# A change to a kernel

A Trainium2 kernel in raw Bass for eight cores. Each change is traced through the code before it is run; then its result is given, and at the end why.

## The inputs

From the reference program:

~~~python
kernel_name = 'mk_hybrid_d1_jaxref_r8_25d5ce'
~~~

The reference program's inputs, by name, type and shape, before any split over the cores:

~~~text
L0_attn_a_x: float32 [2, 1024, 128]
L0_attn_a_w_qkv: float32 [8, 16, 48]
L0_attn_a_w_proj: float32 [8, 16, 16]
L0_attn_a_b_proj: float32 [128]
L0_attn_b_ln1_g: float32 [128]
L0_attn_b_ln1_b: float32 [128]
L0_attn_b_w_qkv: float32 [128, 384]
L0_attn_b_b_qkv: float32 [384]
L0_attn_b_w_out: float32 [128, 128]
L0_attn_b_b_out: float32 [128]
L0_attn_b_ln2_g: float32 [128]
L0_attn_b_ln2_b: float32 [128]
L0_attn_b_w1: float32 [128, 512]
L0_attn_b_b1: float32 [512]
L0_attn_b_w2: float32 [512, 128]
L0_attn_b_b2: float32 [128]
L0_ffn_router_w: float32 [8, 128]
L0_ffn_w1: float32 [8, 512, 128]
L0_ffn_b1: float32 [8, 512]
L0_ffn_w2: float32 [8, 128, 512]
L0_ffn_b2: float32 [8, 128]
~~~

## The kernel

This version passes the check below. Parts that the changes do not touch are left out, as marked.

~~~python
from contextlib import ExitStack
import numpy as np
import concourse.bass as bass
from concourse import mybir
F32 = mybir.dt.float32
F32R = mybir.dt.float32r
BF16 = mybir.dt.bfloat16
ALU = mybir.AluOpType
ACT = mybir.ActivationFunctionType
AX = mybir.AxisListType.X
P = 128
B, N, CORES = 2, 1024, 8
OWN = B * N // CORES
BK = 64
TQ = OWN + BK
NT = N // P
H, D = 16, 8
SCALE = float(D) ** -0.5
EPS = 1e-5
PAIRS, QUADS = H // 2, H // 4
E, FF = 8, 512
LATE_EXPERTS = 2
FC = FF // P
WINDOWS = OWN // BK
K_PARTS = (0, 0, 0, 1, 1, 2)
Q_PARTS = (0, 1, 2, 0, 1, 0)
NR = len(K_PARTS)
PAIR_ROWS = 2 * D
STACK = NR * PAIR_ROWS
MAX_PARTS = 2
MAXROWS = slice(STACK, STACK + MAX_PARTS)
OWN_AT = BK
COLS0 = ((0, OWN_AT, P), (1, OWN_AT + P, P), (2, 0, BK))
# ... lines 34 to 40 stand in the diff
LN1G, LN1B, LN2G, LN2B, BQ, BKC, B1C = 0, 1, 2, 3, 4, 5, 6
STEPS = NT
ON_CHIP = 4
THROUGH_DRAM = ((ON_CHIP, PAIRS),)
STACKS_IN = 16 * 6
MAX_AT = ((1, 4, 7, 11, 14), (2, 4, 8, 12, 14))
TURN_AT = (12, 11)
VALUES_AT = ((0, 5, 8, 12), (3, 6, 10, 11))
NORM_AT = 15
AHEAD_OF = ((1, 3), (1, 4), (2, 0), (2, 1), (2, 2))
FIRST_PAIR = {2: [("max", 1, 2)], 3: [("v", 0)], 4: [("max", 1, 3)], 6: [("max", 1, 4)], 8: [("v", 1)],
# ... lines 52 to 74 left out
AHEAD = [("max", 0, 0), ("max", 0, 1), ("all_k", 1), ("all_q",), ("less_k", 1, 0), ("less_k", 1, 1), ("max", 0, 2),
         ("less_q", 1), ("less_k", 2, 0), ("less_k", 2, 1), ("max", 0, 3), ("less_q", 2), ("max", 0, 4),
         ("stack",), ("turn", 0), ("max", 1, 0), ("max", 1, 1)]
MAIN = AHEAD + [x for p in range(PAIRS) for i in range(2 * STEPS) for x in extras(p, i)]
SLOTTED = [x for x in MAIN if x[0] in ("max", "turn", "norm", "kstack", "qstack")]
# ... lines 80 to 83 left out
def offsets(sizes):
    at, found = 0, {}
    for name, n in sizes.items():
        found[name] = (at, at + n)
        at += n
    return found, at
def build(nc, dram, out):
    with ExitStack() as ctx:
        def sb(name, shape, dt=F32, stack=ctx):
            return stack.enter_context(nc.sbuf_tensor(name, shape, dt))
        sems = {}
        def S(name):
            if name not in sems:
                sems[name] = ctx.enter_context(nc.semaphore(name))
            return sems[name]
        def packed(name, sizes, dt):
            found, total = offsets(sizes)
            whole = sb(name, [P, total], dt)
            return whole, {k: whole[:, a:b] for k, (a, b) in found.items()}
        first, c1 = packed("first", FIRST, F32)
        later, c2 = packed("later", LATER, F32)
        halves, c3 = packed("halves", HALVES, BF16)
        second, c4 = packed("second", SECOND, F32)
        selects, c5 = packed("selects", SELECTS, BF16)
# ... lines 108 to 114 stand in the diff
        identb, less = c3["identb"], c3["less"]
        lessk, lessq = (c3[k].rearrange("p (s m) -> p s m", s=2) for k in ("lessk", "lessq"))
        selk, selq = (c3[k].rearrange("p (s m) -> p s m", s=3) for k in ("selk", "selq"))
        SELK, SELQ = ({1: first_sel} | {p: c5[f"{name}{p}"].rearrange("p (s m) -> p s m", s=3) for p in range(2, ON_CHIP)}
                      for name, first_sel in (("selk", selk), ("selq", selq)))
        causal = c3["causal"]
        tri = c3["tri"].rearrange("p (a b) -> p a b", a=E)
        b2 = sb("b2", [E, P])
        X = sb("X", [P, NT, P])
        XN = sb("XN", [P, NT, P])
        HN = sb("HN", [P, 3, P])
        rs = sb("rs", [P, 3, H])
# ... lines 127 to 133 left out
        hbk = sb("hbk", [P, 1])
        hbv = sb("hbv", [P, P])
        warmth = sb("warmth", [P, 512], BF16)
        XT = sb("XT", [P, N])
# ... lines 138 to 140 left out
        with ExitStack() as one:
            KA = sb("KA", [P, PAIRS, N], BF16, one)
            QZ = sb("QZ", [P, PAIRS, 2, TQ], BF16, one)
            QH = sb("QH", [P, PAIRS, 2, BK], BF16, one)
            Vs = sb("Vs", [P, NT, H, D + 1], F32, one)
# ... lines 146 to 156 left out
        with ExitStack() as two:
            XH = sb("XH", [P, TQ], F32R, two)
            XL = sb("XL", [P, TQ], F32R, two)
            CB = sb("CB", [P, E, TQ], F32, two)
            L = sb("L", [P, 3, E], F32, two)
            beats = sb("beats", [P, 3, E, E], BF16, two)
            ties = sb("ties", [P, 3, E, E], BF16, two)
            rank = sb("rank", [P, 3, E], F32, two)
            lmax = sb("lmax", [P, 3], F32, two)
            apart = sb("apart", [P, 3], F32, two)
            ratios = sb("ratios", [P, 3], F32, two)
            comb = sb("comb", [P, 3, E], F32, two)
            cres = sb("cres", [P, 3, E], F32, two)
            combT = sb("combT", [E, TQ], F32, two)
            yw = [sb(f"yw{j}", [P, TQ], F32, two) for j in range(2)]
            acc = sb("acc", [P, TQ], F32, two)
            with ExitStack() as hidden:
# ... lines 174 to 183 stand in the diff
            OTb = sb("OTb", [P, 2, QUADS, P], F32, two)
            Gb = sb("Gb", [P, FC, OWN], F32, two)
        ps = ctx.enter_context(nc.psum_tensor("ps", [P, 8, 512], F32))
        SB, OB, MB = (0, 1, 2), 3, (4, 6)
        LAST = (6, 5, 7)
        BACK = (0, 6, 3)
        UB, YB, CBB, TB = (0, 1, 2, 3), (4, 5, 6, 7), 6, 7
        REST = slice(ON_CHIP * PAIR_ROWS, P)
        kst = nc.dram_tensor("kst", (3, PAIR_ROWS, PAIRS - ON_CHIP, N), BF16, kind="Internal").ap()
        qst = nc.dram_tensor("qst", (3, PAIR_ROWS, PAIRS - ON_CHIP, 2 * TQ), BF16, kind="Internal").ap()
        block = ctx.enter_context(nc.Block())
        LATE_TURNS = 2 * WINDOWS - 2
        WITH_HALO, ALONE = ((0, P), (1, P), (2, BK)), ((0, P), (1, P))
        NORM_TILES = dict(na=tuple((t, P) for t in range(NT)), n0=WITH_HALO, nb=WITH_HALO,
                          nb2=ALONE, n1=ALONE)
        norm_at, tiles_before = {}, 0
        for tag, tiles in NORM_TILES.items():
# ... lines 201 to 209 left out
        def norm_apply(ve, tag, x, dst, i, rstd_count):
            t, n = NORM_TILES[tag][i]
            ve.wait_ge(S("norm_rstd"), rstd_count)
            nc.vector.tensor_scalar(dst[0:n, t, :], x[0:n, t, :], mv[0:n, t, 0:1], rstd[0:n, t:t + 1],
                                    ALU.subtract, ALU.mult).then_inc(S(f"{tag}_normed"), 1)
        def of_x(t, n):
            return X[0:n, t, :]
        SUMS = dict(n0=(2, 4, 1), nb=(0, 1, 2), nb2=(0, 1), n1=(4, 5))
        def sums(tag):
            return lambda t, n: ps[0:n, SUMS[tag][t], 0:P]
        def put_residual(tag, src, t, n):
            nc.tensor.matmul(sums(tag)(t, n), ident[0:n, 0:n], src[0:n, t, :], start=True, stop=False, skip_group_check=True)
# ... lines 222 to 225 left out
        RSTD_AT = dict(na=0, n0=2, nb=3, nb2=5, n1=6)
# ... lines 227 to 237 left out
        def norm_guard(ve, lo, hi, moments, to, scale, eps):
            ve.wait_ge(S("norm_moments"), moments)
            nc.vector.tensor_scalar(to[:, lo:hi], mv[:, lo:hi, 1], scale, eps, ALU.mult, ALU.add).then_inc(S("norm_guarded"), 1)
# ... lines 241 to 243 left out
        def keep_warm(n, bank=5):
            for _ in range(n):
                nc.tensor.matmul(ps[:, bank, :], warmth[:, 0:P], warmth[:, :], start=True, stop=True)
        def turn(pe, src, cols, bank, normed):
            for i, (t, at, n) in enumerate(cols):
                pe.wait_ge(S(normed), i + 1)
                last = nc.tensor.transpose(ps[:, bank, at:at + n], src[0:n, t, :], ident[0:n, 0:n])
# ... lines 251 to 261 left out
        class Mixture:
            def __init__(self, m, number, cols, residual, normed, warm):
                self.m, self.r, self.cols, self.residual, self.normed, self.warm = m, number, cols, residual, normed, warm
                self.n = sum(n for _, _, n in cols)
# ... lines 266 to 270 left out
            def tensor(self, pe):
                n, e0 = self.n, self.e0
                def up(e):
                    for f in range(FC):
                        w = slice(f * P, (f + 1) * P)
                        if e:
                            pe.wait_ge(S("gelu_out"), FC * (e0 + e - 1) + f + 1)
# ... lines 278 to 283 left out
                        if (e, f) == COMBINE_AT:
                            pe.wait_ge(self.sem("weights"), 1)
                            for t, at, k in self.cols:
                                last = nc.tensor.transpose(ps[0:E, TB, at:at + k], comb[0:k, t, :], ident[0:k, 0:k])
                            last.then_inc(self.sem("combT_full"), 1)
                def down(e):
# ... lines 290 to 294 left out
                    def product(f, a, g, k):
                        return nc.tensor.matmul(y, a[:, e, 1, f * P:(f + 1) * P], g[e % 2][:, f, 0:n],
                                                start=(f == 0 and k == 0), stop=(f == FC - 1 and k == 2))
# ... lines 298 to 316 left out
                pe.wait_ge(S(self.residual), len(self.cols))
                for t, at, k in self.cols:
                    last = nc.tensor.transpose(ps[:, YB[0], at:at + k], X[0:k, t, :], ident[0:k, 0:k])
                last.then_inc(S("residual_turned"), 1)
                keep_warm(*self.warm)
                for i, (t, at, k) in enumerate(self.cols):
                    pe.wait_ge(S(self.normed), i + 1)
                    for bank in (CBB, TB):
                        last = nc.tensor.transpose(ps[:, bank, at:at + k], XN[0:k, t, :], ident[0:k, 0:k])
# ... lines 326 to 328 left out
                for t, at, k in self.cols:
                    last = nc.tensor.matmul(ps[0:k, CBB, t * E:(t + 1) * E], XT[:, at:at + k], rw, start=True, stop=True)
# ... lines 331 to 342 left out
                pe.wait_ge(S("gelu_out"), FC * (e0 + E))
                pe.wait_ge(self.sem("acc"), E - 1)
                for t, at, k in self.cols:
                    nc.tensor.matmul(sums("nb")(t, k), acc[:, at:at + k], ident, start=True, stop=False, skip_group_check=True)
                pe.wait_ge(S("y_weighed"), e0 + E)
                for t, at, k in self.cols:
                    nc.tensor.matmul(sums("nb")(t, k), yw[(E - 1) % 2][:, at:at + k], ident, start=False, stop=True,
                                     skip_group_check=True).then_inc(self.sem("y_turned"), 1)
            def scalar(self, act):
# ... lines 352 to 356 left out
                def gelu(e, f):
                    act.wait_ge(S("up_done"), FC * (e0 + e) + f + 1)
                    if e >= 2 and f == 0:
                        act.wait_ge(S("g_low"), 2 * (e0 + e) - 2)
                    nc.scalar.activation(G[e % 2][:, f, 0:n], ps[:, UB[f], 0:n], ACT.Gelu,
                                         bias=b1e[:, e, f:f + 1]).then_inc(S("gelu_out"), 1)
                def high(e, half):
                    f = 2 * half
                    act.wait_ge(S("gelu_out"), FC * (e0 + e) + f + 2)
# ... lines 366 to 369 left out
                for e in range(E):
                    for f in range(FC):
# ... lines 372 to 378 left out
            def vector(self, ve):
                n, e0 = self.n, self.e0
                ve.wait_ge(self.sem("turned"), 1)
                nc.vector.tensor_copy(XT[:, 0:n], ps[:, CBB, 0:n]).then_inc(self.sem("xt"), 1)
                ve.wait_ge(self.sem("xt"), 1)
                ve.wait_ge(self.sem("xh"), 1)
                nc.vector.tensor_tensor(XL[:, 0:n], XT[:, 0:n], XH[:, 0:n], ALU.subtract).then_inc(self.sem("xl"), 1)
                def high(e):
                    if e >= 2:
                        ve.wait_ge(S("down_done"), e0 + e - 1)
                    ve.wait_ge(S("gelu_out"), FC * (e0 + e) + 2)
                    nc.vector.tensor_copy(GH[e % 2][:, 0:2, 0:n], G[e % 2][:, 0:2, 0:n]).then_inc(S("g_high_first"), 1)
                def low(e, half):
                    f = slice(2 * half, 2 * half + 2)
# ... lines 393 to 402 left out
                def weigh(e):
# ... lines 404 to 407 left out
                    nc.vector.tensor_tensor(yw[e % 2][:, 0:n], ps[:, YB[e % len(YB)], 0:n], CB[:, e, 0:n], ALU.mult)\
# ... lines 409 to 412 left out
                for e in range(2, E):
# ... lines 414 to 418 left out
                    if e == 2:
                        ve.wait_ge(self.sem("bias_full"), 1)
                        ve.wait_ge(self.sem("xh"), 1)
                        nc.vector.tensor_tensor(acc[:, 0:n], acc[:, 0:n], ps[:, CBB, 0:n], ALU.add).then_inc(self.sem("acc0"), 1)
# ... lines 423 to 427 left out
            def route(self, ve, first_half, second_half):
# ... lines 429 to 434 left out
                nt = len(self.cols)
                ve.wait_ge(S("l_clear"), 1)
                ve.wait_ge(self.sem("logits"), 1)
                for t, _, k in self.cols:
# ... lines 439 to 441 left out
                mine = l.unsqueeze(3).broadcast_to([P, nt, E, E])
                theirs = l.unsqueeze(2).broadcast_to([P, nt, E, E])
                ve.wait_ge(done, filled)
                tied = step(nc.vector.tensor_tensor(tie, theirs, mine, ALU.is_equal))
                highest = step(nc.vector.tensor_reduce(lmax[:, 0:nt], l, AX, ALU.max))
                beaten = step(nc.vector.tensor_tensor(beat, theirs, mine, ALU.is_gt))
                ve.wait_ge(done, tied)
                lower = step(nc.vector.tensor_tensor(tie, tie, tri.unsqueeze(1).broadcast_to([P, nt, E, E]), ALU.mult))
                ve.wait_ge(done, highest)
                step(nc.vector.tensor_tensor(cres[:, 0:nt, :], l,
                                             lmax[:, 0:nt].unsqueeze(2).broadcast_to([P, nt, E]), ALU.subtract))
                ve.wait_ge(done, lower)
                beaten = step(nc.vector.tensor_tensor(beat, beat, tie, ALU.add))
                first_half[0]()
                ve.wait_ge(done, beaten)
                ranked = step(nc.vector.tensor_reduce(rank[:, 0:nt, :], beat, AX, ALU.add))
# ... lines 458 to 460 left out
                chosen = step(nc.vector.scalar_tensor_tensor(c, r, 1.0, cres[:, 0:nt, :], ALU.is_equal, ALU.mult))
                ve.wait_ge(done, chosen)
                apart_at = step(nc.vector.tensor_reduce(apart[:, 0:nt], c, AX, ALU.add))
# ... lines 464 to 467 left out
                total = step(nc.vector.tensor_scalar(lmax[:, 0:nt], ratio, 1.0, None, ALU.add))
                second = step(nc.vector.scalar_tensor_tensor(c, r, 1.0, ratio.unsqueeze(2).broadcast_to([P, nt, E]),
                                                             ALU.is_equal, ALU.mult))
# ... lines 471 to 473 left out
                both = step(nc.vector.scalar_tensor_tensor(c, r, 0.0, c, ALU.is_equal, ALU.add))
                ve.wait_ge(done, inverse)
                ve.wait_ge(done, both)
                nc.vector.tensor_tensor(c, c, lmax[:, 0:nt].unsqueeze(2).broadcast_to([P, nt, E]), ALU.mult)\
                  .then_inc(self.sem("weights"), 1)
            def sync(self, sp):
# ... lines 480 to 483 left out
                sp.dma_start(CB[:, :, 0:self.n], combs.unsqueeze(0).broadcast_to([P, E, self.n])).then_inc(self.sem("cb_in"), 16)
            def gpsimd(self, g):
                n, nt = self.n, len(self.cols)
# ... lines 487 to 490 left out
                for e in range(E - 1):
# ... lines 492 to 494 left out
                    nc.gpsimd.tensor_tensor(acc[:, 0:n], acc[:, 0:n], yw[e % 2][:, 0:n], ALU.add).then_inc(self.sem("acc"), 1)
# ... lines 496 to 498 left out
        def _(sp):
# ... lines 500 to 516 left out
            for a, b in THROUGH_DRAM:
                row = 0
                for part, groups in ((0, 3), (1, 2), (2, 1)):
                    rows = PAIR_ROWS * groups
                    sp.dma_start(KA[row:row + rows, a:b, :].rearrange("r a t -> r (a t)"),
                                 kst[part, :, a - ON_CHIP:b - ON_CHIP, :].rearrange("q a t -> q (a t)").unsqueeze(0)
                                 .broadcast_to([groups, PAIR_ROWS, (b - a) * N])).then_inc(S(f"stacks_in{a}"), 16)
# ... lines 524 to 545 left out
        def _(g):
            nc.gpsimd.memset(mhalf[:, :], -0.5).then_inc(S("consts_set"), 1)
            nc.gpsimd.memset(euler[:, :], float(np.e)).then_inc(S("consts_set"), 1)
# ... lines 549 to 551 left out
            nc.gpsimd.memset(Vs[:, :, :, D:D + 1], 1.0).then_inc(S("vs_set"), 1)
            def split_weights(e):
                g.wait_ge(S(f"w_in{e % 2}"), 16 * (e // 2 + 1))
                for i in range(4):
                    c = (slice(None), i // 2, slice(256 * (i % 2), 256 * (i % 2) + 256))
# ... lines 557 to 560 left out
            g.wait_ge(S("later_in"), 16)
            g.wait_ge(S("vs_set"), 1)
            nc.gpsimd.tensor_tensor(hbk[:, :], colb[:, BKC:BKC + 1], hm[:, 0:1], ALU.mult).then_inc(S("hbk_set"), 1)
            nc.gpsimd.tensor_scalar(hbv[:, :], bvb, hm[:, 1:2], None, ALU.mult).then_inc(S("hbv_set"), 1)
            for t, n in ((0, P), (1, P), (2, BK)):
                nc.gpsimd.tensor_tensor(X[0:n, t, :], X[0:n, t, :], bpa[0:n, :], ALU.add).then_inc(S("x_biased"), 1)
            for e in range(E - LATE_EXPERTS):
                split_weights(e)
            norm_power(g, 0, 3, RSTD_AT["n0"] + 1, rstd)
            nc.gpsimd.memset(L[:, :, :], 0.0).then_inc(S("l_clear"), 1)
            mix0.gpsimd(g)
# ... lines 572 to 585 stand in the diff
                v = Vb[:, w0:w1, :, 0:D]
                nc.gpsimd.tensor_tensor(v, v, bias.rearrange("p (h d) -> p h d", h=H).unsqueeze(1)
                                        .broadcast_to([P, w1 - w0, H, D]), ALU.add).then_inc(S("vb_out"), 1)
            g.wait_ge(S("m0_x"), 2)
            g.wait_ge(S("norm_rstd"), RSTD_AT["nb"] + 2)
            for t, n in ALONE:
                nc.gpsimd.tensor_scalar(XN[0:n, t, :], X[0:n, t, :], mv[0:n, t, 0:1], rstd[0:n, t:t + 1],
                                        ALU.subtract, ALU.mult).then_inc(S("nb_normed"), 1)
            g.wait_ge(S("nb_normed"), 2)
            nc.gpsimd.tensor_tensor(XN[:, 0:2, :], XN[:, 0:2, :], bob.unsqueeze(1).broadcast_to([P, 2, P]),
                                    ALU.add).then_inc(S("xn_biased"), 1)
            norm_power(g, 0, 2, RSTD_AT["nb2"] + 1, rstd)
            g.wait_ge(S("nb2_normed"), 2)
            nc.gpsimd.tensor_tensor(XN[:, 0:2, :], XN[:, 0:2, :], b2b.unsqueeze(1).broadcast_to([P, 2, P]),
                                    ALU.add).then_inc(S("xn_biased"), 1)
            g.wait_ge(S("xn_biased"), 2)
            nc.gpsimd.tensor_tensor(X[:, 0:2, :], X[:, 0:2, :], XN[:, 0:2, :], ALU.add).then_inc(S("x_plus"), 1)
# ... lines 603 to 605 left out
        def _(act):
            act.wait_ge(S("first_in"), 16)
            nc.scalar.activation(wq0, wq0, ACT.Copy, scale=SCALE).then_inc(S("wq0_scaled"), 1)
            act.wait_ge(S("second_in"), 16)
            nc.scalar.activation(wq, wq, ACT.Copy, scale=SCALE).then_inc(S("wq_scaled"), 1)
            act.wait_ge(S("na_turned"), 1)
            nc.scalar.activation(XT[:, 0:512], ps[:, 0, :], ACT.Copy).then_inc(S("xt_first"), 1)
            for stage in range(3):
                for i in range(2):
                    c = slice(512 * i, 512 * i + 512)
# ... lines 616 to 640 left out
            def v_out(i):
                act.wait_ge(S("vs_set"), 1)
                act.wait_ge(S("a_v"), i + 1)
                nc.scalar.activation(Vs[:, 4 * i:4 * i + 4, :, 0:D].rearrange("p m h d -> p (m h) d"),
                                     ps[:, OB, :].rearrange("p (m d) -> p m d", d=D), ACT.Copy).then_inc(S("v_out"), 1)
            def turned(p):
# ... lines 647 to 650 left out
                nc.scalar.activation(QZ[MAXROWS, p, :, 0:BK],
# ... lines 652 to 679 left out
            for t, at, n in COLS0:
                act.wait_ge(S("pv_done"), STEPS * QUADS)
                nc.scalar.activation(OT[:, QUADS - 1, at:at + n], ps[:, OB, at:at + n], ACT.Copy).then_inc(S("o_out"), 1)
            for t, at, n in COLS0:
                act.wait_ge(S("o_back"), t + 1)
                nc.scalar.activation(XT[:, at:at + n], ps[:, BACK[t], 0:n], ACT.Copy).then_inc(S("o_xt"), 1)
            nc.scalar.activation(warm[:, :], mhalf[:, 0:1], ACT.Gelu)
            copy_sums(act, "n0", X, "x1")
            mix0.scalar(act)
            nc.scalar.activation(warm[:, :], mhalf[:, 0:1], ACT.Exp)
            copy_sums(act, "nb", X, "m0_x")
            act.wait_ge(S("b_turned"), 1)
            nc.scalar.activation(XT[:, 0:TQ], ps[:, TB, 0:TQ], ACT.Identity, bias=colb[:, LN1B:LN1B + 1],
# ... lines 693 to 704 stand in the diff
            def b_pt(u):
                act.wait_ge(S("b_pturned"), u + 1)
                if u >= 4:
                    act.wait_ge(S("b_pv"), u - 3)
                nc.scalar.activation(PT[u % 4][:, :, :], ps[:, 4 + u % 2, :].rearrange("p (a n) -> p a n", a=4),
                                     ACT.Copy).then_inc(S("b_pt"), 1)
            def b_xt(t):
                act.wait_ge(S("ob_back"), t + 1)
                nc.scalar.activation(XT[:, t * P:(t + 1) * P], ps[:, 2 + t, 0:P], ACT.Copy).then_inc(S("ob_xt"), 1)
            def b_out(u):
                act.wait_ge(S("b_pv"), u + 1)
                w, i = u // 2, u % 2
                at = BK * (w % 2)
                nc.scalar.activation(OTb[:, w // 2, 2 * i:2 * i + 2, at:at + BK],
                                     ps[:, 6 + i, 0:2 * BK].rearrange("p (q n) -> p q n", q=2),
# ... lines 720 to 723 left out
            for w0, w1, scale in ((0, 1, hm[:, 1:2]), (1, WINDOWS, 1.0)):
                nc.scalar.activation(Vb[:, w0:w1, :, 0:D].rearrange("p w h d -> p (w h) d"),
                                     ps[:, 6, w0 * P:w1 * P].rearrange("p (m d) -> p m d", d=D), ACT.Copy,
                                     scale=scale).then_inc(S("vb_scaled"), 1)
            b_exp(1)
            for u in range(2 * WINDOWS):
                if u < LATE_TURNS:
                    b_pt(u)
                if u + 2 < 2 * WINDOWS:
# ... lines 733 to 735 left out
            b_out(2 * WINDOWS - 1)
# ... lines 737 to 741 left out
            nc.scalar.activation(XT[:, 0:OWN], ps[:, TB, 0:OWN], ACT.Identity, bias=colb[:, LN2B:LN2B + 1],
                                 scale=colb[:, LN2G:LN2G + 1]).then_inc(S("b2_xt"), 1)
            for f in range(FC):
                act.wait_ge(S("mlp_up"), f + 1)
                nc.scalar.activation(Gb[:, f, :], ps[:, f, 0:OWN], ACT.Gelu, bias=colb[:, B1C + f:B1C + f + 1])\
# ... lines 747 to 753 left out
        def _(ve):
# ... lines 755 to 769 left out
            nc.vector.tensor_copy(XT[:, 512:1024], ps[:, 1, :]).then_inc(S("xt_second"), 1)
# ... lines 771 to 775 left out
            def gather_halo(a, b):
                nc.vector.tensor_copy(QH[0:STACK, a:b, :, :], QZ[0:STACK, a:b, :, 0:BK]).then_inc(S("qh_out"), 1)
# ... lines 778 to 789 left out
            def head_norm(q, bank):
                ve.wait_ge(S("o_turned"), q + 1)
                for t0, t1, n in ((0, 2, P), (2, 3, BK)):
                    o = ps[0:n, bank, t0 * P:t1 * P].rearrange("p (t h c) -> p t h c", t=t1 - t0, h=4)
                    r = rs[0:n, t0:t1, 4 * q:4 * q + 4]
                    nc.vector.reciprocal(r, o[:, :, :, D]).then_inc(S("rs_ready"), 1)
                for i, (t0, t1, n) in enumerate(((0, 2, P), (2, 3, BK))):
# ... lines 797 to 799 left out
                    nc.vector.tensor_tensor(
                        HN[0:n, t0:t1, 32 * q:32 * q + 32].rearrange("p t (h d) -> p t h d", h=4), o[:, :, :, 0:D],
                        r.unsqueeze(3).broadcast_to([n, t1 - t0, 4, D]), ALU.mult).then_inc(S("o_normed"), 1)
            seen = 0
            for item in SLOTTED:
                bank = MB[slot_of(item)]
                if item[0] == "max":
# ... lines 807 to 818 left out
                    nc.vector.tensor_reduce(mx[:, p % 2, c:c + 1], ps[:, bank:bank + 2, :].rearrange("p a n -> p (a n)"),
                                            AX, ALU.max, negate=True).then_inc(S("max_done"), 1)
# ... lines 821 to 833 left out
            for t, _, n in COLS0:
                ve.wait_ge(S("o_turned"), QUADS + t)
                nc.vector.reciprocal(rs[0:n, t, 4 * QUADS - 4:4 * QUADS],
                                     ps[0:n, LAST[t], 0:P].rearrange("p (h c) -> p h c", h=4)[:, :, D]).then_inc(S("rs_ready"), 1)
            for t, _, n in COLS0:
                ve.wait_ge(S("rs_ready"), 2 * QUADS - 1 + t)
                nc.vector.tensor_tensor(
                    HN[0:n, t, P - 32:P].rearrange("p (h d) -> p h d", h=4),
                    ps[0:n, LAST[t], 0:P].rearrange("p (h c) -> p h c", h=4)[:, :, 0:D],
                    rs[0:n, t, 4 * QUADS - 4:4 * QUADS].unsqueeze(2).broadcast_to([n, 4, D]), ALU.mult).then_inc(S("o_normed"), 1)
            norm_vector(ve, "n0", X, XN, "a_projected", "x1")
            mix0.vector(ve)
            for i in range(3):
                ve.wait_ge(S("m0_y_turned"), i + 1)
                norm_moments(ve, "nb", sums("nb"), i)
            for i in range(3):
                norm_aggregate(ve, "nb", i)
            norm_guard(ve, 0, 3, norm_at["nb"] + 3, rstd2, 1.0 + EPS, EPS * EPS)
            norm_guard(ve, 0, 3, norm_at["nb"] + 3, rstd, 1.0, EPS)
            ve.wait_ge(S("norm_rstd"), RSTD_AT["nb"] + 1)
            for t, n in WITH_HALO:
                ve.wait_ge(S("m0_x"), t + 1)
# ... lines 856 to 881 stand in the diff
                nc.vector.reciprocal(rs[:, t, :], o[:, :, D]).then_inc(S("b_inverse"), 1)
                ve.wait_ge(S("b_inverse"), t + 1)
                nc.vector.tensor_tensor(HN[:, t, :].rearrange("p (h d) -> p h d", h=H), o[:, :, 0:D],
                                        rs[:, t, :].unsqueeze(2).broadcast_to([P, H, D]), ALU.mult).then_inc(S("ob_normed"), 1)
            def b_pt(u):
                ve.wait_ge(S("b_pturned"), u + 1)
                ve.wait_ge(S("b_pv"), u - 3)
                nc.vector.tensor_copy(PT[u % 4][:, :, :], ps[:, 4 + u % 2, :].rearrange("p (a n) -> p a n", a=4))\
                  .then_inc(S("b_pt_late"), 1)
            for u in range(2 * WINDOWS):
                b_max(u)
                b_shift(u)
            for t, u in enumerate(range(LATE_TURNS, 2 * WINDOWS)):
# ... lines 895 to 900 left out
        def _(pe):
# ... lines 902 to 908 left out
            halo_and_rest = ps[:, 0:2, :].rearrange("p b n -> p (b n)")[:, 0:2 * TQ].rearrange("p (a n) -> p a n", a=2)[:, :, 0:BK]
            nc.tensor.transpose(halo_and_rest, XN[:, 2, :], ident)
            nc.tensor.transpose(ps[:, 0, TQ + BK:512], XN[:, 3, :], ident).then_inc(S("na_turned"), 1)
# ... lines 912 to 915 left out
            def first_of_k(i):
                pe.wait_ge(S(("xt_first", "xt_second")[i]), 1)
                nc.tensor.matmul(ps[0:STACK, 2 + i, :], wk0, XT[:, 512 * i:512 * i + 512], start=True, stop=True)\
                  .then_inc(S("k0_ready"), 1)
            def first_of_q(j):
                pe.wait_ge(S("wq0_scaled"), 1)
                nc.tensor.matmul(ps[0:STACK, 4 + j, 0:TQ], wq0[:, j, :], XT[:, 0:TQ], start=True, stop=True).then_inc(S("q0_ready"), 1)
            def less_k0(stage, i):
                pe.wait_ge(S("k0_copied"), 2 * (stage - 1) + i + 1)
                nc.tensor.matmul(ps[0:STACK, 2 + i, :], lessk[0:STACK, stage - 1, :],
                                 first_k[0:STACK, stage - 1, 512 * i:512 * i + 512],
                                 start=False, stop=True, skip_group_check=True).then_inc(S("k0_ready"), 1)
            def less_q0(stage, j):
                pe.wait_ge(S("q0_copied"), 2 * (stage - 1) + j + 1)
                nc.tensor.matmul(ps[0:STACK, 4 + j, 0:TQ], lessq[0:STACK, stage - 1, :], first_q[0:STACK, stage - 1, j, :],
                                 start=False, stop=True, skip_group_check=True).then_inc(S("q0_ready"), 1)
# ... lines 932 to 944 left out
            def do_all_k(i):
                nc.tensor.matmul(ps[:, i, :], wk, XT[:, 512 * i:512 * i + 512], start=True, stop=True).then_inc(S("k_ready"), 1)
            def do_all_q():
                pe.wait_ge(S("wq_scaled"), 1)
                pe.wait_ge(S("k0_copied"), 6)
                for j in range(2):
                    last = nc.tensor.matmul(ps[:, 2 + j, 0:TQ], wq[:, j * P:(j + 1) * P], XT[:, 0:TQ], start=True, stop=True)
                last.then_inc(S("q_ready"), 1)
            def do_less_k(stage, i):
                pe.wait_ge(S(f"k_copied{i}"), stage)
                nc.tensor.matmul(ps[:, i, :], less, partk[:, stage - 1, 512 * i:512 * i + 512],
                                 start=False, stop=True, skip_group_check=True).then_inc(S("k_ready"), 1)
            def do_less_q(stage):
                pe.wait_ge(S("q_copied"), stage)
                for j in range(2):
                    last = nc.tensor.matmul(ps[:, 2 + j, 0:TQ], less, partq[:, stage - 1, j, :],
                                            start=False, stop=True, skip_group_check=True)
# ... lines 962 to 975 left out
            def do_v(i):
                if i:
                    pe.wait_ge(S("v_out"), 1)
                for t in range(4):
                    m = 4 * i + t
                    last = nc.tensor.matmul(ps[:, OB, t * P:(t + 1) * P], XT[:, m * P:(m + 1) * P], wv, start=True, stop=True)
                last.then_inc(S("a_v"), 1)
            do_all_k(0)
            def slot_free(item):
                at = SLOTTED.index(item)
                if at < 2:
                    return
                before = SLOTTED[at - 2]
# ... lines 989 to 998 left out
            def do_max(p, c):
# ... lines 1000 to 1010 left out
                if c < 4:
                    at = OWN_AT + P * (c % 2)
                    q = QZ[0:STACK, p, c // 2, at:at + P]
# ... lines 1014 to 1020 left out
            def do_turn(p):
# ... lines 1022 to 1024 left out
                for c in range(5):
                    o = ps[MAXROWS, bank, c * P:(c + 1) * P] if c < 4 else ps[MAXROWS, bank + 1, 0:P]
                    last = nc.tensor.matmul(o, mparts[:, p % 2, c, :], identb, start=True, stop=True)
                last.then_inc(S("turned"), 1)
            def do_norm(q):
# ... lines 1030 to 1032 left out
                for t, at, n in COLS0:
                    last = nc.tensor.transpose(ps[0:n, bank, t * P:(t + 1) * P], OT[:, q, at:at + n], ident)
                last.then_inc(S("o_turned"), 1)
            def do_pv(q, k):
# ... lines 1037 to 1041 left out
                for h in range(4):
                    last = nc.tensor.matmul(ps[32 * h:32 * h + D + 1, OB, 0:TQ], Vs[:, k, 4 * q + h, :],
# ... lines 1044 to 1063 left out
            DO = dict(kstack=do_kstack, qstack=do_qstack, max=do_max, turn=do_turn, norm=do_norm, pv=do_pv, less_k=do_less_k, less_q=do_less_q,
                      stack=do_stack, v=do_v, all_k=do_all_k, all_q=do_all_q)
# ... lines 1066 to 1086 left out
            for i, (t, at, n) in enumerate(COLS0):
                pe.wait_ge(S("o_out"), QUADS + i)
                nc.tensor.transpose(ps[0:n, LAST[t], 0:P], OT[:, QUADS - 1, at:at + n], ident).then_inc(S("o_turned"), 1)
            put_residual("n0", X, *WITH_HALO[-1])
            for t, at, n in COLS0:
                pe.wait_ge(S("o_normed"), 2 * QUADS - 1 + t)
                nc.tensor.transpose(ps[:, BACK[t], 0:n], HN[0:n, t, :], ident[0:n, 0:n]).then_inc(S("o_back"), 1)
            keep_warm(1)
            pe.wait_ge(S("later_in"), 16)
            for t, at, n in COLS0:
                pe.wait_ge(S("o_xt"), t + 1)
                nc.tensor.matmul(sums("n0")(t, n), XT[:, at:at + n], wpa, start=False, stop=True, skip_group_check=True)\
                  .then_inc(S("a_projected"), 1)
            keep_warm(4)
            pe.wait_ge(S("small_in"), 16)
            mix0.tensor(pe)
            keep_warm(10, 3)
# ... lines 1104 to 1113 stand in the diff
                                            start=True, stop=True)
# ... lines 1115 to 1134 stand in the diff
                if u >= 2:
                    pe.wait_ge(S("b_pt"), u - 1)
                for a in range(4):
                    last = nc.tensor.transpose(ps[:, 4 + u % 2, a * P:(a + 1) * P], PB[u % 4][:, a, :], ident)
                last.then_inc(S("b_pturned"), 1)
            def b_values(u):
                w, i = u // 2, u % 2
                if u < LATE_TURNS:
                    pe.wait_ge(S("b_pt"), u + 1)
                else:
                    pe.wait_ge(S("b_pt_late"), u - LATE_TURNS + 1)
                if u == 0:
                    pe.wait_ge(S("vb_out"), 2)
# ... lines 1148 to 1159 stand in the diff
                    last = nc.tensor.transpose(ps[:, t, q * P:(q + 1) * P], OTb[:, t, q, :], ident)
# ... lines 1161 to 1166 stand in the diff
                put_residual("nb2", XN, t, P)
            def b_project(t):
# ... lines 1169 to 1182 stand in the diff
                    b_values(u - 1)
            b_back(0)
            b_values(2 * WINDOWS - 1)
            b_heads(1)
            b_project(0)
            b_back(1)
            b_project(1)
            keep_warm(9, 6)
            turn(pe, HN, COLS1, TB, "nb2_normed").then_inc(S("b2_turned"), 1)
            keep_warm(3, 6)
            pe.wait_ge(S("b2_xt"), 1)
            for f in range(FC):
                nc.tensor.matmul(ps[:, f, 0:OWN], w1b[:, f * P:(f + 1) * P], XT[:, 0:OWN], start=True, stop=True).then_inc(S("mlp_up"), 1)
# ... lines 1196 to 1198 left out
            for f in range(FC):
                pe.wait_ge(S("mlp_gelu"), f + 1)
                for t in range(2):
                    ins = nc.tensor.matmul(sums("n1")(t, P), Gb[:, f, t * P:(t + 1) * P], w2b[:, f, :],
                                           start=False, stop=(f == FC - 1), skip_group_check=True)
                    if f == FC - 1:
# ... lines 1205 to 1207 left out
def kernel(**inputs):
# ... lines 1209 to 1211 left out
    a = {k: np.ascontiguousarray(v) for k, v in inputs.items()}
    f32, bf16 = np.float32, ml_dtypes.bfloat16
    def blockdiag(w):
        g, ci, co = w.shape
        full = np.zeros((g * ci, g * co), f32)
# ... lines 1217 to 1219 left out
    def rows(v):
        return np.broadcast_to(v, (P, v.shape[0]))
    def selector(parts, pair=1):
        full = np.zeros((P, 3, STACK), f32)
        for r, part in enumerate(parts):
            for i in range(PAIR_ROWS):
                full[PAIR_ROWS * pair + i, part, PAIR_ROWS * r + i] = 1
        return full.reshape(P, -1)
    def taking_off(parts):
        full = np.zeros((P, 2, STACK), f32)
        for r, part in enumerate(parts):
            for i in range(PAIR_ROWS * r, PAIR_ROWS * (r + 1)):
                full[i, :part, i] = -1
        return full.reshape(P, -1)
    wqkv = blockdiag(a["L0_attn_a_w_qkv"])
# ... lines 1235 to 1243 stand in the diff
    bq = a["L0_attn_b_b_qkv"]
    cols = [a["L0_attn_b_ln1_g"], a["L0_attn_b_ln1_b"], a["L0_attn_b_ln2_g"], a["L0_attn_b_ln2_b"],
            bq[0:P], bq[P:2 * P]] + [a["L0_attn_b_b1"][f * P:(f + 1) * P] for f in range(FC)]
    cols += [np.zeros(P, f32)] * (12 - len(cols))
    def pack(sizes, parts, dt):
        for name, n in sizes.items():
            assert parts[name].shape == (P, n), (name, parts[name].shape)
        return np.ascontiguousarray(np.concatenate([parts[k] for k in sizes], axis=1).astype(dt) if dt is bf16
                                    else np.concatenate([parts[k] for k in sizes], axis=1))
# ... lines 1253 to 1261 stand in the diff
                                  wq0=np.tile(wq[:, :, 0].reshape(P, 2, PAIR_ROWS), (1, 1, NR)).reshape(P, 2 * STACK)), f32),
        "second": pack(SECOND, dict(wq=wq.reshape(P, 2 * P), wk=wqkv[:, P:2 * P], wv=wqkv[:, 2 * P:]), f32),
        "halves": pack(HALVES, dict(identb=np.eye(P, dtype=f32), less=-np.eye(P, dtype=f32),
                                    lessk=taking_off(K_PARTS), lessq=taking_off(Q_PARTS),
                                    selk=selector(K_PARTS), selq=selector(Q_PARTS),
                                    causal=causal, tri=rows(np.tril(np.ones((E, E), f32), -1).reshape(-1))), bf16),
        "selects": pack(SELECTS, {f"{name}{p}": selector(parts, p) for p in range(2, ON_CHIP)
                                  for name, parts in (("selk", K_PARTS), ("selq", Q_PARTS))}, bf16),
        "b2": a["L0_ffn_b2"],
        "ones": np.ones((MAX_PARTS, PAIRS * N), bf16),
        "ffn_w": np.ascontiguousarray(np.stack(
            [a["L0_ffn_w1"].transpose(0, 2, 1),
             a["L0_ffn_w2"].reshape(E, P, FC, P).transpose(0, 3, 2, 1).reshape(E, P, FF)], axis=2)),
# ... lines 1275 to 1277 left out
    for c in range(CORES):
        row, start = c // (CORES // B), OWN * (c % (CORES // B))
        order = np.roll(np.arange(N), BK - start)
        order = np.concatenate([order[BK:TQ], order[0:BK], order[TQ:]])
        hm = np.ones((P, 2), f32)
        if start == 0:
            hm[:, 0] = 0
            hm[0:BK, 1] = 0
        in_maps.append({f"in_{k}": v for k, v in shared.items()}
                       | {"in_x": np.ascontiguousarray(x[row, order]), "in_later": pack(LATER, later | {"hm": hm}, f32)})
# ... lines 1288 to 1290 left out
    out = nc.dram_tensor("out", (OWN, P), F32, kind="ExternalOutput").ap()
    build(nc, dram, out)
    r = run_bass_kernel_spmd(nc, in_maps, core_ids=list(range(CORES)))
    return np.concatenate([r.results[c]["out"] for c in range(CORES)]).reshape(B, N, P)
~~~

## The check

Each version is built for the chip and then run in the instruction-level simulator with its race detector on. The run must end, and the outputs must be finite and agree with the reference within bounds. A version can fail by a data race, a semaphore race, a deadlock, NaN or inf, wrong values, a read of memory that it has not written, or a refusal by the build. The simulator fills memory that was never written with NaN and refuses most reads of bytes that still belong to an earlier tile.

## Change 1, to the kernel above

~~~diff
--- before.py
+++ after.py
@@ -34,7 +34,7 @@
 COLS1 = ((0, 0, P), (1, P, P))
 FIRST = dict(ident=P, wk0=STACK, wq0=2 * STACK)
 SECOND = dict(wq=2 * P, wk=P, wv=P)
-LATER = dict(wpa=P, bpa=P, rw=E, b1e=E * FC, colb=12, maskh=H, hm=2,
+LATER = dict(wpa=P, bpa=P, rw=E, b1e=E * FC, colb=12, mask4=4, hm=2,
              wqkvb=3 * P, bvb=P, bob=P, b2b=P, wob=P, w1b=FF, w2b=FC * P)
 HALVES = dict(identb=P, less=P, lessk=2 * STACK, lessq=2 * STACK, selk=3 * STACK, selq=3 * STACK, causal=P, tri=E * E)
 SELECTS = dict(selk2=3 * STACK, selq2=3 * STACK, selk3=3 * STACK, selq3=3 * STACK)
@@ -108,7 +108,7 @@
         ident, wk0 = c1["ident"], c1["wk0"]
         wq0 = c1["wq0"].rearrange("p (j m) -> p j m", j=2)
         wq, wk, wv = (c4[k] for k in SECOND)
-        wpa, bpa, rw, colb, maskh, hm = (c2[k] for k in ("wpa", "bpa", "rw", "colb", "maskh", "hm"))
+        wpa, bpa, rw, colb, mask4, hm = (c2[k] for k in ("wpa", "bpa", "rw", "colb", "mask4", "hm"))
         wqkvb, bvb, bob, b2b, wob, w1b = (c2[k] for k in ("wqkvb", "bvb", "bob", "b2b", "wob", "w1b"))
         w2b = c2["w2b"].rearrange("p (f c) -> p f c", c=P)
         b1e = c2["b1e"].rearrange("p (e f) -> p e f", f=FC)
@@ -174,10 +174,9 @@
                 G = [sb(f"G{j}", [P, FC, TQ], F32, hidden) for j in range(2)]
                 GH = [sb(f"GH{j}", [P, FC, TQ], F32R, hidden) for j in range(2)]
                 GL = [sb(f"GL{j}", [P, FC, TQ], F32R, hidden) for j in range(2)]
-            QF = sb("QF", [P, OWN], F32, two)
-            QM = sb("QM", [P, WINDOWS, H, BK], F32, two)
+            QM = sb("QM", [P, WINDOWS, 4, BK], F32, two)
             KT = sb("KT", [P, TQ], F32, two)
-            Vb = sb("Vb", [P, WINDOWS, H, 32], F32, two)
+            Vb = sb("Vb", [P, WINDOWS, H, D + 1], F32, two)
             PB = [sb(f"PB{j}", [P, 4, P], F32, two) for j in range(4)]
             PT = [sb(f"PT{j}", [P, 4, P], F32, two) for j in range(4)]
             mxb = sb("mxb", [P, 4, PAIRS // 2], F32, two)
@@ -572,14 +571,7 @@
             norm_power(g, 0, 3, RSTD_AT["nb"] + 1, rstd2)
             norm_power(g, 0, 3, RSTD_AT["nb"] + 2, rstd)
             g.wait_ge(S("later_in"), 16)
-            nc.gpsimd.memset(Vb[:, :, :, :], 0.0).then_inc(S("vb_zero"), 1)
-            g.wait_ge(S("vb_zero"), 1)
             nc.gpsimd.memset(Vb[:, :, :, D:D + 1], 1.0).then_inc(S("vb_set"), 1)
-            g.wait_ge(S("bq_out"), 1)
-            for w, h in ((1, slice(8, H)), (2, slice(0, H)), (3, slice(0, H))):
-                nh = h.stop - h.start
-                nc.gpsimd.tensor_tensor(QM[:, w, h, :], QF[:, w * BK:(w + 1) * BK].unsqueeze(1).broadcast_to([P, nh, BK]),
-                                        maskh[:, h].unsqueeze(2).broadcast_to([P, nh, BK]), ALU.mult).then_inc(S("qm_late"), 1)
             g.wait_ge(S("hbv_set"), 1)
             g.wait_ge(S("vb_scaled"), 2)
             for w0, w1, bias in ((0, 1, hbv), (1, WINDOWS, bvb)):
@@ -693,12 +685,8 @@
                                  scale=colb[:, LN1G:LN1G + 1]).then_inc(S("b_xt"), 1)
             act.wait_ge(S("b_k"), 1)
             act.wait_ge(S("hbk_set"), 1)
-            nc.scalar.activation(KT[:, 0:BK], ps[:, 1, 0:BK], ACT.Identity, bias=hbk[:, 0:1], scale=hm[:, 0:1]).then_inc(S("bk_out"), 1)
-            nc.scalar.activation(KT[:, BK:P], ps[:, 1, BK:P], ACT.Identity, bias=colb[:, BKC:BKC + 1]).then_inc(S("bk_out"), 1)
-            act.wait_ge(S("b_k"), 2)
-            nc.scalar.activation(KT[:, P:TQ], ps[:, 4, P:TQ], ACT.Identity, bias=colb[:, BKC:BKC + 1]).then_inc(S("bk_out"), 1)
-            act.wait_ge(S("b_q"), 2)
-            nc.scalar.activation(QF[:, :], ps[:, 5, 0:OWN], ACT.Identity, bias=colb[:, BQ:BQ + 1]).then_inc(S("bq_out"), 1)
+            nc.scalar.activation(KT[:, 0:BK], ps[:, 4, 0:BK], ACT.Identity, bias=hbk[:, 0:1], scale=hm[:, 0:1]).then_inc(S("bk_out"), 1)
+            nc.scalar.activation(KT[:, BK:TQ], ps[:, 4, BK:TQ], ACT.Identity, bias=colb[:, BKC:BKC + 1]).then_inc(S("bk_out"), 1)
             def b_exp(u):
                 act.wait_ge(S("b_shifted"), u + 1)
                 nc.scalar.activation(PB[u % 4][:, :, :], PB[u % 4][:, :, :], ACT.Exp).then_inc(S("b_exp"), 1)
@@ -856,26 +844,27 @@
                 nc.vector.tensor_scalar(HN[0:n, t, :], X[0:n, t, :], mv[0:n, t, 0:1], rstd2[0:n, t:t + 1],
                                         ALU.subtract, ALU.mult).then_inc(S("nb1_normed"), 1)
             ve.wait_ge(S("b_q"), 1)
-            def spread(w, i):
-                h = slice(8 * i, 8 * i + 8)
-                q = ps[:, 3, w * BK:(w + 1) * BK].unsqueeze(1).broadcast_to([P, 8, BK])
-                nc.vector.scalar_tensor_tensor(QM[:, w, h, :], q, colb[:, BQ:BQ + 1], maskh[:, h].unsqueeze(2).broadcast_to([P, 8, BK]),
-                                               ALU.add, ALU.mult).then_inc(S("qm_early"), 1)
+            def spread(w):
+                q = ps[:, 5, w * BK:(w + 1) * BK].unsqueeze(1).broadcast_to([P, 4, BK])
+                nc.vector.scalar_tensor_tensor(QM[:, w, :, :], q, colb[:, BQ:BQ + 1], mask4.unsqueeze(2).broadcast_to([P, 4, BK]),
+                                               ALU.add, ALU.mult).then_inc(S("qm_out"), 1)
             def scores_of(u):
-                return ps[:, u % 4, :].rearrange("p (a n) -> p a n", n=P)
+                x = 2 * (u % 2)
+                return ps[:, x:x + 2, 0:2 * P].rearrange("p b (k n) -> p k b n", k=2)
+            def by_pairs(tile):
+                return tile.rearrange("p (k b) n -> p k b n", b=2)
             def b_max(u):
                 ve.wait_ge(S("b_scored"), u + 1)
-                nc.vector.tensor_reduce(mxb[:, u % 4, :], scores_of(u), AX, ALU.max).then_inc(S("b_max"), 1)
+                nc.vector.tensor_reduce(mxb[:, u % 4, :].rearrange("p (k b) -> p k b", b=2), scores_of(u), AX, ALU.max).then_inc(S("b_max"), 1)
             def b_shift(u):
                 ve.wait_ge(S("b_max"), u + 1)
                 if u >= 4:
                     ve.wait_ge(S("b_pturned"), u - 3)
-                nc.vector.tensor_tensor(PB[u % 4][:, :, :], scores_of(u),
-                                        mxb[:, u % 4, :].unsqueeze(2).broadcast_to([P, 4, P]),
+                nc.vector.tensor_tensor(by_pairs(PB[u % 4][:, :, :]), scores_of(u),
+                                        mxb[:, u % 4, :].rearrange("p (k b) -> p k b", b=2).unsqueeze(3).broadcast_to([P, 2, 2, P]),
                                         ALU.subtract).then_inc(S("b_shifted"), 1)
-            spread(0, 0)
-            spread(0, 1)
-            spread(1, 0)
+            for w in range(WINDOWS):
+                spread(w)
             def b_norm(t):
                 ve.wait_ge(S("ob_turned"), t + 1)
                 o = ps[:, t, :].rearrange("p (h c) -> p h c", h=H)
@@ -1104,10 +1093,8 @@
             turn(pe, HN, COLS0, TB, "nb1_normed").then_inc(S("b_turned"), 1)
             keep_warm(3, 3)
             pe.wait_ge(S("b_xt"), 1)
-            nc.tensor.matmul(ps[:, 1, 0:P], wqkvb[:, P:2 * P], XT[:, 0:P], start=True, stop=True).then_inc(S("b_k"), 1)
-            nc.tensor.matmul(ps[:, 3, 0:OWN], wqkvb[:, 0:P], XT[:, BK:TQ], start=True, stop=True).then_inc(S("b_q"), 1)
-            nc.tensor.matmul(ps[:, 4, P:TQ], wqkvb[:, P:2 * P], XT[:, P:TQ], start=True, stop=True).then_inc(S("b_k"), 1)
             nc.tensor.matmul(ps[:, 5, 0:OWN], wqkvb[:, 0:P], XT[:, BK:TQ], start=True, stop=True).then_inc(S("b_q"), 1)
+            nc.tensor.matmul(ps[:, 4, 0:TQ], wqkvb[:, P:2 * P], XT[:, 0:TQ], start=True, stop=True).then_inc(S("b_k"), 1)
             def b_all_values():
                 for w in range(WINDOWS):
                     last = nc.tensor.matmul(ps[:, 6, w * P:(w + 1) * P], XT[:, w * BK:w * BK + P], wqkvb[:, 2 * P:3 * P],
@@ -1115,20 +1102,20 @@
                 last.then_inc(S("b_v"), 1)
             def b_scores(u):
                 w, i = u // 2, u % 2
-                if u % 2 == 0 and w < 2:
-                    pe.wait_ge(S("bk_out"), 2 + w)
-                if u < 3:
-                    pe.wait_ge(S("qm_early"), u + 1)
-                else:
-                    pe.wait_ge(S("qm_late"), w)
-                if u >= 4:
-                    pe.wait_ge(S("b_shifted"), u - 3)
-                nc.tensor.matmul(ps[:, u % 4, :].rearrange("p (a n) -> p a n", a=4)[:, :, BK:P], identb,
-                                 causal[:, BK:P].unsqueeze(1).broadcast_to([P, 4, BK]), start=True, stop=False, skip_group_check=True)
+                x = 2 * (u % 2)
+                if u >= 2:
+                    pe.wait_ge(S("b_shifted"), u - 1)
+                for b in range(2):
+                    nc.tensor.matmul(ps[:, x + b, 0:2 * P].rearrange("p (k n) -> p k n", k=2)[:, :, BK:P], identb,
+                                     causal[:, BK:P].unsqueeze(1).broadcast_to([P, 2, BK]), start=True, stop=False, skip_group_check=True)
+                if u == 0:
+                    pe.wait_ge(S("bk_out"), 2)
+                pe.wait_ge(S("qm_out"), w + 1)
                 for a in range(4):
-                    h = 2 * (4 * i + a)
-                    last = nc.tensor.matmul(ps[:, u % 4, a * P:(a + 1) * P], QM[:, w, h:h + 2, :].rearrange("p j n -> p (j n)"),
-                                            KT[:, w * BK:w * BK + P], start=False, stop=(a == 3), skip_group_check=True)
+                    r = slice(32 * a, 32 * a + 32)
+                    at = a // 2 * P
+                    last = nc.tensor.matmul(ps[:, x + a % 2, at:at + P], QM[r, w, 2 * i:2 * i + 2, :].rearrange("p j n -> p (j n)"),
+                                            KT[r, w * BK:w * BK + P], start=False, stop=(a >= 2), skip_group_check=True)
                 last.then_inc(S("b_scored"), 1)
             def b_turn(u):
                 pe.wait_ge(S("b_exp"), u + 1)
@@ -1148,12 +1135,13 @@
                 if u >= 2:
                     pe.wait_ge(S("ob_out"), u - 1)
                 for g in range(8):
-                    last = nc.tensor.matmul(ps[32 * (g % 4):32 * (g % 4) + 32, 6 + i, (g // 4) * BK:(g // 4 + 1) * BK],
-                                            Vb[:, w, 8 * i + g, :], PT[u % 4][:, g // 2, (g % 2) * BK:(g % 2 + 1) * BK],
+                    h = 4 * (g // 2) + 2 * i + g % 2
+                    last = nc.tensor.matmul(ps[32 * (g % 4):32 * (g % 4) + D + 1, 6 + i, (g // 4) * BK:(g // 4 + 1) * BK],
+                                            Vb[:, w, h, :], PT[u % 4][:, g // 2, (g % 2) * BK:(g % 2 + 1) * BK],
                                             start=True, stop=True, skip_group_check=True)
                 last.then_inc(S("b_pv"), 1)
             def b_heads(t):
-                pe.wait_ge(S("b_shifted"), 5 + t)
+                pe.wait_ge(S("b_shifted"), 2 * WINDOWS - 1)
                 for q in range(QUADS):
                     if q % 2 == 0:
                         pe.wait_ge(S("ob_out"), 4 * t + 3 + q // 2)
@@ -1161,6 +1149,7 @@
                 last.then_inc(S("ob_turned"), 1)
             def b_back(t):
                 pe.wait_ge(S("ob_normed"), t + 1)
+                pe.wait_ge(S("b_shifted"), 2 * WINDOWS)
                 nc.tensor.transpose(ps[:, 2 + t, 0:P], HN[:, t, :], ident).then_inc(S("ob_back"), 1)
                 if t == 0:
                     pe.wait_ge(S("xn_biased"), 1)
@@ -1169,14 +1158,14 @@
                 pe.wait_ge(S("ob_xt"), t + 1)
                 nc.tensor.matmul(sums("nb2")(t, P), XT[:, t * P:(t + 1) * P], wob, start=False, stop=True, skip_group_check=True)\
                   .then_inc(S("b_projected"), 1)
-            for u in range(4):
+            for u in range(2):
                 b_scores(u)
                 if u == 1:
                     b_all_values()
             for u in range(2 * WINDOWS):
                 b_turn(u)
-                if u + 4 < 2 * WINDOWS:
-                    b_scores(u + 4)
+                if u + 2 < 2 * WINDOWS:
+                    b_scores(u + 2)
                 if u == LATE_TURNS:
                     b_heads(0)
                 if u:
@@ -1235,9 +1224,11 @@
     wq = np.zeros((P, 2, H // 2, 2, D), f32)
     for j in range(2):
         wq[:, j, :, j] = wqkv[:, 0:P].reshape(P, H // 2, 2, D)[:, :, j]
-    maskh = np.zeros((P, H), f32)
-    for h in range(H):
-        maskh[h * D:(h + 1) * D, h] = SCALE
+    mask4 = np.zeros((P, 4), f32)
+    for s in range(4):
+        for g in range(4):
+            mask4[32 * g + s * D:32 * g + (s + 1) * D, s] = SCALE
+    by_unit = np.concatenate([np.arange(h * D, (h + 1) * D) for i in range(2) for g in range(4) for h in (4 * g + 2 * i, 4 * g + 2 * i + 1)])
     causal = np.zeros((P, P), f32)
     for i in range(P):
         causal[i, BK + i % BK + 1:] = -1e30
@@ -1253,9 +1244,9 @@
     later = dict(wpa=blockdiag(a["L0_attn_a_w_proj"]), bpa=rows(a["L0_attn_a_b_proj"]),
                  rw=a["L0_ffn_router_w"].T,
                  b1e=a["L0_ffn_b1"].reshape(E, FC, P).transpose(2, 0, 1).reshape(P, E * FC),
-                 colb=np.stack(cols, axis=1), maskh=maskh, wqkvb=a["L0_attn_b_w_qkv"],
+                 colb=np.stack(cols, axis=1), mask4=mask4, wqkvb=a["L0_attn_b_w_qkv"],
                  bvb=rows(bq[2 * P:3 * P]), bob=rows(a["L0_attn_b_b_out"]), b2b=rows(a["L0_attn_b_b2"]),
-                 wob=a["L0_attn_b_w_out"], w1b=a["L0_attn_b_w1"],
+                 wob=a["L0_attn_b_w_out"][by_unit], w1b=a["L0_attn_b_w1"],
                  w2b=a["L0_attn_b_w2"].reshape(FC, P, P).transpose(1, 0, 2).reshape(P, FC * P))
     shared = {
         "first": pack(FIRST, dict(ident=np.eye(P, dtype=f32), wk0=np.tile(wqkv[:, P:P + PAIR_ROWS], (1, NR)),
~~~

### Trace

**Step 1. Hunks in order.**
- LATER and its unpacking: `maskh` [P,16] becomes `mask4` [P,4].
- Buffers: `QF` goes, `QM` becomes [P,4,4,64], `Vb` becomes [P,4,16,9].
- GpSimd: the zero memset of `Vb` and the late `QM` products go, with `vb_zero`, `bq_out`, `qm_late`.
- Scalar: K is read from bank 4 only, and `bk_out` ends at 2.
- Vector: `spread(w)` from bank 5; scores of a unit lie in banks x and x+1, x = 2*(u%2).
- Tensor: one Q product (bank 5) and one K product (bank 4); scores are 32-row products; values write 9 rows; waits in `b_heads` and `b_back`; the loop runs two units ahead.
- Host: `mask4`, `by_unit`, and `wob` rows permuted.

**Step 2. Is every removed increment free of waits?** The printed waits on `vb_zero`, `bq_out`, `qm_early` and `qm_late` are removed with them. `b_q` and `b_k` now reach 1, and their waits ask for 1. `bk_out` reaches 2, and unit 0 waits for 2. `qm_out` reaches 4, and units 6 and 7 wait for w+1 = 4. The counts agree.

**Step 3. Does head selection agree with the host?** Unit u has i = u%2. Product a takes rows 32a..32a+31 and slots 2i, 2i+1 of `QM`. `mask4[32g+sD.., s]` leaves head 4a+s, so the heads are 4a+2i and 4a+2i+1. It goes to bank x + a%2, column block a//2. `scores_of` reads `p k b n` with a = 2k+b, and `by_pairs` uses the same order, as does `mxb`. Values take `PT[:, g//2, ...]` with h = 4*(g//2)+2i+g%2: for i=1, g=5, h = 8+2+1 = 11, which is pair a=2, j=1. The output slot is 8i+g = 13, and `by_unit` lists for i=1, g=2 the heads 10, 11 at slots 12, 13. They match.

**Step 4. Are unwritten PSUM rows read?** Values write rows 32s..32s+8, and `b_out` copies all partitions of banks 6 and 7, columns 0:128. Bank 6 was filled on all partitions by `b_all_values` (4 × 128 columns); bank 7 by the turn into `TB`, columns 0:320. The remaining rows are old and finite. After the transpose `b_norm` uses only `0:D` and `D` of each 32. This closes. `Vb` is covered too: ones at D, values at 0:D.

**Step 5. Do the shifted buffers collide with G, GH or GL?** They follow the closed `hidden` stack, so they reuse its bytes. The new order is QM at 0–4096, KT to 5376, Vb to 7680, then PB and PT. The earliest writer is the `Vb` memset on GpSimd, behind `norm_power(... RSTD_AT["nb"] + 2 ...)`. The visible chain is gelu, high and low, down, `y_weighed`, `y_turned`, moments, guard. The last readers of the hidden tiles lie before it. The body of `norm_power` is not printed.

**Step 6. Reuse of banks 4 and 5.** `b_turn(0)` writes bank 4 after `b_scores(0)` waited for `bk_out` 2. `b_turn(1)` writes bank 5 after `b_exp` 2, which follows `b_shift(1)`, queued on VectorE behind all four spreads; VectorE is a strict FIFO, and the next op starts only as the pipe empties. Closed.

**Step 7. Reuse of banks 0 to 3.** `b_scores(2)` waits for `b_shifted` 1, unit 0's shift, the last reader of banks 0 and 1. `b_scores(7)` waits for 6, that of unit 5. `b_heads` waits for 7, unit 6, the last in banks 0 and 1; `b_back` waits for 8 before writing bank 2. Right on the first, middle and last trips.

**Step 8. Can the shorter lookahead deadlock?** Turn(0) needs exp(0), from scores(0). Scores(2) needs shift(0). Exp(2) needs scores(2), issued before turn(1). Values(0) follows scores(3) and needs `b_pt` 1. `b_heads(0)` needs `b_shifted` 7 and `ob_out` 4, both ahead of it. The visible lines make no cycle; lines 733–735 are left out.

**Step 9. Operands.** Reductions read [P,2,2,128], and the subtraction has three free dims, as `beat` already has. One tensor input is from PSUM. Matmul operands start at 0, 32, 64 and 96, which the Trainium skill's TensorE page allows, and both operands of a product share the start.

**Step 10. Accumulation bits in the score banks.** Each causal product has `start=True`, once per bank, on columns 64:128 and 192:256. By the skill's PSUM page that clears the bits of the whole bank, so the following `start=False` products overwrite the untouched columns and add to the masked ones. The sums come out right provided the writes do not collide.

**Step 11. Do two of the four products meet in a bank?** For u=0, x=0:
- a=0: rows 0–31, bank 0, columns 0:128.
- a=1: rows 32–63, bank 1, columns 0:128.
- a=2: rows 64–95, bank 0, columns 128:256.
- a=3: rows 96–127, bank 1, columns 128:256.

The operands are `QM[r, w, ...]` and `KT[r, ...]` with r = 32a, so each product is its own row tile. Outputs cover all 128 partitions, so a=0 and a=2 share bank 0 in every quadrant, and a=1 and a=3 share bank 1.

Does queue order separate them? The skill's TensorE page says products in different row groups run concurrently, starting about 4 ns apart; starts and ends are in order, but execution overlaps. Its PSUM page states that different row tiles may not access one bank at the same time, that software must synchronise them, and that disjoint columns do not help. Between a=0 and a=2 stands only a=1, in a third row group, and no `wait_ge`. The alternation `x + a % 2` separates neighbours, not products two apart.

**Step 12. Are other adjacencies of this kind covered?** The causal products use all 128 rows, so they share every row group with the 32-row products, and no such pair of disjoint row tiles arises there. Values use all 128 rows and differ only in column tile, which is allowed. For u=1 the same fault recurs in banks 2 and 3.

**Step 13. Weighing.** Layout, counts, reuse and host permutation agree. The remaining fault is the unordered pair of row-tile writes into one bank, met at the first `b_scores(0)` and at every unit. The forecast is a PSUM bank conflict, reported as a data race. The doubt is whether the detector models overlap of TensorE row tiles; without that the values should agree.

Verdict before the run: it fails with a data race (chance of passing: 42 in 100).

### Result

The version failed with a data race.

~~~text
PsumBankConflict: PSUM bank conflict (core 0): PE WRITE(ps) and the earlier PE WRITE(ps) both use PSUM bank 0, partitions 0-31, and nothing orders them: the earlier instruction is PE instruction #730 and engine PE is only synchronized with PE instructions through #727. PSUM collision: two Tensor Engine matmuls from different row tiles (stationary operands at SBUF partitions 0 and 64, tiling mode 32x128) write the same PSUM bank quadrant (partitions 0-127 and 0-127) without ordering. The PE array runs different row tiles of one tiling mode concurrently; on trn2 this is NRT error 1004 (PSUM_COLLISION) at 4 or more fp32 columns per matmul and silently wrong sums at 1-2 columns.
Prior Instruction I-2745 :  PE Matmult wait:S[qm_out]>=1 out=[dt.float32@ps_set:[[4096, 128], [1, 128]]] in=[dt.float32@KT_set:[[320, 32], [1, 128]], dt.float32@QM_set:[[1024, 32], [1, 128]]] start_tensor_calc=False stop_tensor_calc=False tile_size=(32, 128) tile_position=(0, 0) 
Current Instruction I-2747 :  PE Matmult out=[dt.float32@ps_set+128:[[4096, 128], [1, 128]]] in=[dt.float32@KT_set+20480:[[320, 32], [1, 128]], dt.float32@QM_set+65536:[[1024, 32], [1, 128]]] start_tensor_calc=False stop_tensor_calc=True tile_size=(32, 128) tile_position=(64, 0) 
~~~

## Trying a fix

Step 11 found this: PE #730 is product a=0 and I-2747 is a=2, row tiles 0 and 64, both in bank 0 with synchronization only through #727. A completion wait after a=1 must separate each pair and keeps the two-bank layout.

~~~diff
--- before.py
+++ after.py
@@ -1117,4 +1117,7 @@
                     last = nc.tensor.matmul(ps[:, x + a % 2, at:at + P], QM[r, w, 2 * i:2 * i + 2, :].rearrange("p j n -> p (j n)"),
                                             KT[r, w * BK:w * BK + P], start=False, stop=(a >= 2), skip_group_check=True)
+                    if a == 1:
+                        last.then_inc(S("b_half"), 1)
+                        pe.wait_ge(S("b_half"), u + 1)
                 last.then_inc(S("b_scored"), 1)
             def b_turn(u):
~~~

Matmuls complete in program order, so the count from a=1 covers a=0 as well, and a=2 and a=3 then start after both. Units run in order 0 to 7, so u + 1 is exact and no cycle arises. The patch adds one semaphore where the change removed more. Reuse two units later is already behind b_shifted. The remaining risk is a second fault in the value or score banks that the early stop hid. Chance of passing: 85 in 100.

The patched version passed the check.

The run confirms that the wait removes the reported conflict and that no second fault showed; the patched version was not run on a chip. The patch cures the fault in all eight units, since one count after a=1 covers a=0 as well. It gives up the overlap of the first two products with the last two, including pairs in different banks. The printed lines show no other place to mend.

## Why change 1 failed

The decider is TensorE row tiling. By the PSUM page, different row tiles may not write one bank × quadrant at the same time, and software must order them; disjoint columns do not help. Before the change the score products contracted all 128 rows, so they formed no separate row tiles. A chip would be harmed: that page measured the collision error at four or more columns, and these products write 128.

The trace in hindsight. The forecast was right, and step 11 decided it.

Step 6 is false in "the next op starts only as the pipe empties": the VectorE page adds that a next op that is not held starts earlier. The FIFO queue and the `b_exp` wait behind `b_shift(1)` are what remain of that argument.

Step 5 rested on the unprinted `norm_power`, and step 8 on left-out scalar lines; the patched version's pass shows neither a race nor a deadlock there. The first result settles the doubt of step 13: the detector does model row-tile overlap.

To carry over. When a full-height matmul is cut into products on operand slices of fewer partitions, list row tile, bank and output quadrants for every product. Two products from different row tiles of one tiling mode that write the same bank × quadrant need between them a wait that covers the earlier one's completion, or an explicit drain, however far apart the columns are; a wait on anything else does not order them.
